# A change to a kernel

A Trainium2 kernel in raw Bass. Each change is traced through the code before it is run; then its result is given, and at the end why.

## The inputs

The reference program's inputs, by name, type and shape:

~~~text
L0_attn_x: float32 [4, 512, 256]
L0_attn_w_qkv: float32 [768, 256]
L0_attn_b_qkv: float32 [768]
L0_attn_w_out: float32 [256, 256]
L0_attn_b_out: float32 [256]
L0_ffn_Wr: float32 [256, 12]
L0_ffn_br: float32 [12]
L0_ffn_w1: float32 [12, 256, 640]
L0_ffn_b1: float32 [12, 640]
L0_ffn_w2: float32 [12, 640, 256]
L0_ffn_b2: float32 [12, 256]
L0_ffn_Wp1: float32 [256, 128]
L0_ffn_bp1: float32 [128]
L0_ffn_Wp2: float32 [128, 1]
L0_ffn_bp2: float32 [1]
~~~

## The kernel

This version passes the check below. Parts that the changes do not touch are left out, as marked.

~~~python
from contextlib import ExitStack
import numpy as np
import concourse.bass as bass
from concourse import mybir
ALU = mybir.AluOpType
ACT = mybir.ActivationFunctionType
AX = mybir.AxisListType
F32 = mybir.dt.float32
F16 = mybir.dt.float16
BF16 = mybir.dt.bfloat16
I32 = mybir.dt.int32
U32 = mybir.dt.uint32
P = 128
B, N, D = 4, 512, 256
T = B * N // P
NC = N // P
E, K, I = 12, 3, 640
KC, IC = D // P, I // P
W = 2
NB = 35
# ... lines 21 to 23 left out
TOKENS = T * P
SPARE = 2 * P
LANES = 2
# ... lines 27 to 31 left out
SLOT = 2 * IC * P
X_SCALE = 1024.0
H_SHIFT = 2.0 ** -14
# ... lines 35 to 73 left out
        self.eng, self.sem, self.n = eng, sem, 0
# ... lines 75 to 77 left out
    def settle(self):
        self.eng.wait_ge(self.sem, self.n)
def build(nc, x, w_qkvT, b_qkv, b_qkT, w_outT, b_out, Wr, br, w1, b1T, w2, b2, Wp1, bp1, Wp2, bp2, cst, dmask,
          xn_dram, sums_dram, out):
    ctx = ExitStack()
    with ctx:
        def sb(name, shape, dt=F32):
            return ctx.enter_context(nc.sbuf_tensor(name, shape, dt))
        def sem(name):
            return ctx.enter_context(nc.semaphore(name))
# ... lines 88 to 91 left out
        X = sb("X", [P, T, D])
# ... lines 93 to 100 left out
        Wp1_s = sb("Wp1_s", [P, KC, P])
        bp1_s = sb("bp1_s", [P, 1])
        Wp2_s = sb("Wp2_s", [P, 1])
        Wp2_b = sb("Wp2_b", [P, P])
        bp2_s = sb("bp2_s", [P, 1])
# ... lines 106 to 108 left out
        ones = sb("ones", [P, P])
        eps = sb("eps", [P, 1])
        ss = sb("ss", [P, E * 2])
        ssb = sb("ssb", [P, E * 2])
        dsc = sb("dsc", [P, E])
        n2 = sb("n2", [P, E * 2])
# ... lines 115 to 121 stand in the diff
        cntm = sb("cntm", [P, E])[:, :]
        eob = sb("eob", [P, NB], I32)
        token = sb("token", [P, NT], I32)
        place = sb("place", [P, NT], I32)
        mv = sb("mv", [P, T, 2])
        rstd = sb("rstd", [P, T])
        stats_next = sb("stats_next", [P, 6])
        mv_next = sb("mv_next", [P, 2])
# ... lines 130 to 136 stand in the diff
            return C[:, o:o + n]
        ident = const("ident")
        AR = 12600
        A = sb("A", [P, AR])
# ... lines 141 to 155 left out
        HF = [carve(W * I) for _ in range(2)]
        HH = [carve(W * I, F16) for _ in range(2)]
        HL = [carve(W * I, F16) for _ in range(2)]
        YO = [carve(W * D) for _ in range(2)]
        temps_at = ASSIGN * NT
        xn_at = temps_at + T * D
        XN = carve(T * D, at=xn_at).rearrange("p (i d) -> p i d", i=T)
        O = XN
        junk = carve(SLOT, BF16, at=AR - SLOT // 2)
        XTH = [carve(2 * D, F16, at=q * 2 * D).rearrange("p (m c) -> p m c", m=2 * KC) for q in range(AHEAD)]
        XTL = [carve(2 * D, F16, at=(q * 2 + 1) * D).rearrange("p (m c) -> p m c", m=2 * KC) for q in range(AHEAD)]
# ... lines 167 to 173 stand in the diff
        r3 = "p (i e) -> p i e"
        stats = sb("stats", [P, T, 6])
        carve(T * 6, at=temps_at)
        CB = A[:, top["at"]:top["at"] + NB * E]
# ... lines 178 to 199 left out
        EWS = carve(T * E)
# ... lines 201 to 228 left out
        S = carve(B * G * P).rearrange("p (b g e) -> p b g e", b=B, g=G)
# ... lines 230 to 242 left out
        bank = [PS[:, i, :] for i in range(8)]
        x_in = [sem(f"x_in{j}") for j in range(NC)]
# ... lines 245 to 252 left out
        scaled = sem("scaled")
# ... lines 254 to 269 left out
        weight_ready = sem("weight_ready")
        counted = sem("counted")
# ... lines 272 to 275 left out
        w_ready = sem("w_ready")
# ... lines 277 to 282 left out
        xl_ready = sem("xl_ready")
        layer1 = sem("layer1")
        relu_done = sem("relu_done")
        hh_ready = sem("hh_ready")
        hl_ready = sem("hl_ready")
# ... lines 288 to 296 stand in the diff
        tail_low = sem("tail_low")
        tail_second = sem("tail_second")
        tail_y = sem("tail_y")
        zeros_ready = sem("zeros_ready")
# ... lines 301 to 303 left out
        pool_psum = sem("pool_psum")
        pool_ready = sem("pool_ready")
        hid_psum = sem("hid_psum")
        hid_ready = sem("hid_ready")
        phi_psum = sem("phi_psum")
        phi_exp = sem("phi_exp")
        x_out = sem("x_out")
        x_new = sem("x_new")
# ... lines 312 to 334 left out
        a_bn = sem("a_bn")
        a_stat = sem("a_stat")
        FREE = 2
# ... lines 338 to 350 stand in the diff
        @block.sync
        def _(sp):
            for j in range(NC):
                sp.dma_start(Xc[:, j], x_t[:, j]).then_inc(x_in[j], 16)
                if j == 1:
                    sp.dma_start(C[:, :], cst).then_inc(small_in, 16)
            sp.dma_start(Wr_s[:, :, :], Wr.rearrange("(k p) e -> p k e", p=P)).then_inc(small_in, 16)
            sp.dma_start(br_s[:, :], bcast_row(br, E)).then_inc(small_in, 16)
            sp.dma_start(b1_s[:, :], b1T).then_inc(small_in, 16)
            sp.dma_start(Wp2_s[:, :], Wp2).then_inc(small_in, 16)
            sp.dma_start(bp2_s[:, :], bcast_row(bp2, 1)).then_inc(small_in, 16)
            sp.dma_start(bp1_s[:, :], bp1.rearrange("(p a) -> p a", a=1)).then_inc(small_in, 16)
            sp.dma_start(Wp1_s[:, :, :], Wp1.rearrange("(k p) j -> p k j", p=P)).then_inc(small_in, 16)
            def store_rows(f):
                for g in range(4):
                    sp.wait_ge(xn_dve, 8 * f + 2 * (g + 1))
                    sp.wait_ge(xn_act, 8 * f + 2 * (g + 1))
                    sp.dma_start(xn_t[:, 4 * g:4 * g + 4, :], XN[:, 4 * g:4 * g + 4, :]).then_inc(xn_stored, 16)
            for e in range(E):
                if e == E // 2:
                    store_rows(0)
                sp.dma_start(W1[:, (e + 1) * SLOT:(e + 2) * SLOT].rearrange("p (k i) -> p k i", k=KC),
                             w1[e].rearrange("(k p) i -> p k i", p=P)).then_inc(w_in[e], 16)
# ... lines 374 to 382 stand in the diff
                step = 0
                def after_a_block():
                    nonlocal step
                    step += 1
                    sp.wait_ge(y_sent[0], 16 * W * step)
                for k in range(KC):
                    rows = w_qkvT[k * P:(k + 1) * P, :]
                    after_a_block()
                    sp.dma_start(wqk_s[:, k, :], rows[:, 0:2 * D]).then_inc(attn_w_in, 16)
                    after_a_block()
                    sp.dma_start(wv_s[:, k, :], rows[:, 2 * D:3 * D]).then_inc(attn_w_in, 16)
                    sp.dma_start(wo_s[:, k, :], w_outT[k * P:(k + 1) * P, :]).then_inc(attn_w_in, 16)
                sp.dma_start(bo_s, bcast_row(b_out, D)).then_inc(attn_w_in, 16)
                sp.dma_start(bv_s, bcast_row(b_qkv[2 * D:3 * D], D)).then_inc(attn_w_in, 16)
                sp.dma_start(bqk_s[:, :], b_qkT).then_inc(attn_w_in, 16)
                for lane in range(LANES):
                    for piece in range(CLEARS):
                        after_a_block()
                        clear_sums(1, lane, piece, CLEARS)
            for f in calls:
                if f == 1:
                    store_rows(1)
                sp.wait_ge(table_psum, f + 1)
                for q in range(2):
                    sp.wait_ge(gathered[q], 16 * W * (TURNS[q] * f + 1))
                sp.dma_start(b2w, b2.rearrange("(a e) h -> a (e h)", a=1).to_broadcast([P, E * D])).then_inc(b2_in, 16)
                if f == 0:
                    sp.wait_ge(zeros_ready, 1)
                    for lane in range(LANES):
# ... lines 412 to 431 stand in the diff
        def _(pool):
            def gather(f, b):
                q = b % 2
                pool.wait_ge(transposed, f * NB + b + 1)
                pool.sem_inc(pool_held, 1)
# ... lines 437 to 442 left out
            def scatter(f, b):
                q = b % 2
                if b >= 2:
                    pool.wait_ge(y_sent[q], landed(f, b))
                    pool.sem_inc(pool_held, 1)
                if b < NB - 1:
                    pool.wait_ge(y_ready, FREE + f * NB + b + 1)
                    pool.sem_inc(pool_held, 1)
                for u in range(W):
                    if b == NB - 1:
                        pool.wait_ge(tail_y, W * f + u + 1)
                        pool.sem_inc(pool_held, 1)
                    at = b * W + u
                    nc.gpsimd.indirect_dma_start(
                        sums_dram[f][q][:, :],
                        bass.IndirectOffsetOnAxis(ap=place[:, at:at + 1], axis=0),
                        YO[q][:, u * D:(u + 1) * D], None, compute_op=ALU.add).then_inc(y_sent[q], 16)
# ... lines 460 to 463 left out
            for f in calls:
# ... lines 465 to 468 left out
                pool.wait_ge(sums_cleared[f], 16 * LANES * (1, CLEARS)[f])
# ... lines 470 to 472 left out
                    scatter(f, b)
                if f == 0:
# ... lines 475 to 481 stand in the diff
                        pool.sem_inc(pool_held, 1)
                        xi = X[:, bass.ds(t, 1), :].rearrange("p a d -> p (a d)")
# ... lines 484 to 492 stand in the diff
        def _(act):
            def square_sum(e, n):
                if n == 0:
                    act.wait_ge(w_in[e], 32)
                if e or n:
                    act.wait_ge(squares, 2 * e + n)
                raw = (W1, W2)[n]
                nc.scalar.activation(junk, raw[:, (e + 1) * SLOT:(e + 2) * SLOT], ACT.Square,
                                     accum_out=ss[:, 2 * e + n:2 * e + n + 1]).then_inc(squares, 1)
# ... lines 502 to 506 left out
            def deviation(n, first=0, end=T):
                act.wait_ge(var_ready, n + 1)
                nc.scalar.activation(rstd[:, first:end], nmr[:, first:end], ACT.Sqrt).then_inc(sd_ready, 1)
# ... lines 510 to 514 left out
            def attention():
                deviation(1, 0, B)
                act.wait_ge(attn_w_in, 16 * 9)
                def normalise(t, b, ahead=True):
# ... lines 519 to 521 left out
                    nc.scalar.activation(XNa[b % 2], X[:, bass.ds(t, 1), :].rearrange("p a d -> p (a d)"),
                                         ACT.Identity, bias=nmr[:, bass.ds(t, 1)],
                                         scale=rstd[:, bass.ds(t, 1)]).then_inc(a_xn, 1)
                def columns(t, b):
                    act.wait_ge(a_tp, t + 3)
                    act.wait_ge(a_kv, t + 1)
                    nc.scalar.copy(XTa[b % 2], bank[4][:, 0:D].rearrange("p (k c) -> p k c", k=KC)).then_inc(a_xt, 1)
                def queries_keys(t):
# ... lines 530 to 532 left out
                    for n, dst in ((0, QR[:, 0]), (2, KT[:, 0]), (1, QR[:, 1]), (3, KT[:, 1])):
                        nc.scalar.activation(dst, bank[4][:, n * P:(n + 1) * P], ACT.Identity,
                                             bias=bqk_s[:, n:n + 1]).then_inc(a_qk, 1)
                def rows_out(t):
                    act.wait_ge(a_pv, t * 2 + 4)
                    act.wait_ge(a_out, t + 1)
                    nc.scalar.copy(AT, bank[6][:, 0:D]).then_inc(a_at, 1)
# ... lines 540 to 558 left out
            def routing(f):
                deviation((T - B + 2) * f)
                for i in range(1, T, 2):
                    nc.scalar.activation(XN[:, i, :], X[:, i, :], ACT.Identity, bias=nmr[:, i:i + 1],
                                         scale=rstd[:, i:i + 1]).then_inc(xn_act, 1)
# ... lines 564 to 566 left out
                for n in range(2):
                    act.wait_ge(diffs_ready, 2 * f + n + 1)
                    src, dst = ((DX, EX), (D3, E3))[n]
                    nc.scalar.activation(dst, src, ACT.Exp).then_inc(exps_ready, 1)
# ... lines 571 to 583 left out
                if f == 0:
                    act.wait_ge(scaled, 1)
                    high_parts(0)
                    for m in range(2):
                        square_sum(9, m)
            def weighted_b2(e):
                nc.scalar.mul(b2w[:, bass.ds(e * D, D)], b2w[:, bass.ds(e * D, D)],
                              wexp[:, bass.ds(e, 1)]).then_inc(b2w_ready, 1)
            def blocks(f):
                def high(b, q):
                    act.wait_ge(transposed, FREE + f * NB + b + 1)
                    act.wait_ge(layer1, f * NB + b + 1)
                    nc.scalar.mul(XH[q], TB, X_SCALE).then_inc(xh_ready, 1)
                def relu(b, q):
# ... lines 598 to 603 stand in the diff
                                                   scale=H_SHIFT)
                    ins.then_inc(relu_done, 1)
                def relu_tail():
# ... lines 607 to 609 left out
                    for p, (start, stop_) in enumerate(TAIL):
                        act.wait_ge(tail_first, len(TAIL) * f + p + 1)
                        for c in range(start, stop_):
                            ins = nc.scalar.activation(HF[0][:, c * W * P:(c + 1) * W * P], hidden(0, c),
                                                       ACT.Relu, bias=b1s[:, bass.ds(e * IC + c, 1)],
                                                       scale=H_SHIFT)
                        ins.then_inc(tail_relu, 1)
                    act.wait_ge(tail_relu, len(TAIL) * (f + 1))
                    act.sem_inc(relu_done, 1)
# ... lines 619 to 634 stand in the diff
                    weighted_b2(2)
                    relu(1, 1)
                    high_parts(3)
                    weighted_b2(3)
                    act.wait_ge(scaled, 2)
                    with act.Fori(1, PREP) as j:
                        for q in range(2):
                            b = j * 2 + q
                            if q:
                                high(j * 2 + 2, 0)
# ... lines 645 to 649 left out
                    first_plain = PREP
                else:
# ... lines 652 to 655 left out
                    act.wait_ge(w_ready, 2)
                    for half in range(2):
                        for m in range(E // 2 * half, E // 2 * (half + 1)):
                            weighted_b2(m)
                        if half == 0:
                            relu(1, 1)
                    first_plain = 1
                with act.Fori(first_plain, (NB - 1) // 2) as j:
                    for q in range(2):
                        high(j * 2 + (q + 1), 1 - q)
# ... lines 666 to 676 stand in the diff
            for f in calls:
                routing(f)
# ... lines 679 to 683 left out
        def _(pe):
            def matmul(out_, l, r, start, stop_):
                return nc.tensor.matmul(out_, l, r, start=start, stop=stop_, skip_group_check=True)
            def norms(half):
                pe.wait_ge(squares, E * (half + 1))
                cols = slice(E * half, E * (half + 1))
                matmul(norm_sums(half), ones[:, :], ss[:, cols], True, False)
                matmul(norm_sums(half), ones[:, :], ssb[:, cols], False, True).then_inc(normed, 1)
            def routing(f):
                if f == 0:
                    matmul(bank[3][:, 0:KC * E], ones[:, :], b1s[:, 0:KC * E], True, True).then_inc(wr_normed, 1)
# ... lines 695 to 720 left out
                matmul(bank[1][:, 256:256 + T * E], ones_h[:, :], M, True, True).then_inc(counted, 1)
# ... lines 722 to 729 left out
            def blocks(f):
                def transposes(b, q):
                    pe.wait_ge(gathered[q], gcount(f, b, q))
                    pe.wait_ge(xl_ready, f * NB + b + 2)
                    for u in range(W):
                        for k in range(KC):
                            ins = nc.tensor.transpose(TB[:, k, u * P:(u + 1) * P],
                                                      XG[q][:, u * D + k * P:u * D + (k + 1) * P], ident)
# ... lines 738 to 744 stand in the diff
                        pe.wait_ge(w_lo, prepared)
                    pe.wait_ge(xl_ready, FREE + f * NB + b + 1)
                    pe.wait_ge(relu_done, f * NB + b + 1)
                    for c in range(IC):
                        dst = hidden(q, c)
                        n = 0
                        for k in range(KC):
                            for part, src in ((0, XH), (0, XL), (1, XH)):
                                w = w1h[:, bass.ds(e * (2 * SLOT) + (part * SLOT + k * I + c * P), P)]
                                ins = matmul(dst, w, src[q][:, k, :], n == 0, n == 5)
# ... lines 755 to 764 stand in the diff
                    pe.wait_ge(hl_ready, FREE + f * NB + b + 1)
                    pe.wait_ge(y_ready, f * NB + b + 2)
                    n = 0
                    for c in range(IC):
                        for part, src in ((0, HH), (0, HL), (1, HH)):
                            w = w2h[:, bass.ds(e * (2 * SLOT) + (part * SLOT + c * D), D)]
                            for u in range(W):
                                ins = matmul(bank[7][:, u * D:(u + 1) * D],
                                             src[q][:, (c * W + u) * P:(c * W + u + 1) * P], w,
                                             n == 0 and u == 0, n == 14)
                            n += 1
                    ins.then_inc(layer2, 1)
# ... lines 777 to 784 stand in the diff
                                pe.wait_ge(tail_low, len(TAIL) * f + c // 2 + 1)
                            for part, src in ((0, HH), (0, HL), (1, HH)):
                                w = w2h[:, bass.ds(e * (2 * SLOT) + (part * SLOT + c * D), D)]
                                ins = matmul(tail_result(u), src[0][:, (c * W + u) * P:(c * W + u + 1) * P], w,
                                             n == 0, n == 14)
# ... lines 790 to 811 stand in the diff
                            first(j * 2 + (u + 1), 1 - u, j * 8 + (4 * u + 12))
# ... lines 813 to 820 stand in the diff
                        first(j * 2 + (u + 1), 1 - u)
                        second(j * 2 + u, u)
                transposes(NB - 1, 0)
                first(NB - 2, 1)
                second(NB - 3, 0)
                first(NB - 1, 0, tail=True)
                second(NB - 2, 1)
                second_tail()
            def gcount(f, b, q):
# ... lines 830 to 855 stand in the diff
                    pe.wait_ge(a_xn, t + 1)
                    pe.wait_ge(a_qk, t * 4 + 1)
                    for k in range(KC):
                        ins = nc.tensor.transpose(bank[4][:, k * P:(k + 1) * P], XNa[b % 2][:, k * P:(k + 1) * P],
                                                  ident)
# ... lines 861 to 876 left out
                def scores(t, g):
# ... lines 878 to 880 left out
                    for s in range(2):
                        q = (QE, QO)[s]
                        for r in range(4):
                            rows = slice(32 * r, 32 * r + 32)
# ... lines 885 to 939 left out
            pe.sem_inc(a_tp, 2)
            pe.sem_inc(a_kv, 2)
            pe.sem_inc(a_sc, 1)
            pe.sem_inc(a_pv, 2)
            pe.sem_inc(a_out, 1)
            pe.sem_inc(transposed, FREE)
            pe.sem_inc(layer1, FREE)
            pe.sem_inc(layer2, FREE)
# ... lines 948 to 954 left out
        @block.vector
        def _(dve):
# ... lines 957 to 972 stand in the diff
                v.tensor_scalar(bp2_s[:, :], bp2_s[:, :], -1.0, None, ALU.mult)
                step(v.tensor_tensor(b1s[:, :], b1_s[:, :], b1_s[:, :], ALU.mult))
                step(v.tensor_copy(Wp2_b[:, :], Wp2_s[:, :].to_broadcast([P, P])))
                step.settle()
                step(v.tensor_reduce(ssb[:, :].rearrange("p (e n) -> p e n", n=2)[:, :, 0],
                                     b1s[:, :].rearrange("p (e c) -> p e c", c=IC), AX.X, ALU.add))
# ... lines 979 to 981 left out
            def power_of_two(norm2, cols, scale, inverse):
# ... lines 983 to 991 left out
                half = ibits[:, cols] if cols.stop - cols.start == 1 else ibits[:, cols].rearrange(
# ... lines 993 to 996 left out
            def router_weights():
# ... lines 998 to 1011 left out
                dve.sem_inc(wr_ready, 1)
            def scales(half):
# ... lines 1014 to 1016 left out
                dve.wait_ge(normed, half + 1)
                power_of_two(norm_sums(half), cols, iscl[:, es, 0:2], iscl[:, es, 2:4])
                v.tensor_scalar(wscale[:, es, :].bitcast(I32), iscl[:, es, :], 23, None,
                                ALU.logical_shift_left).then_inc(scaled, 1)
            def low_parts(e):
                v = nc.vector
                for n, (raw, cut) in enumerate(((W1, w1h), (W2, w2h))):
                    dve.wait_ge(w_hi, e * 2 + (n + 1))
                    dve.wait_ge(w_lo, e * 4 + (2 * n + 2))
                    for piece in range(2):
                        at = piece * (SLOT // 2)
                        v.scalar_tensor_tensor(cut[:, bass.ds(e * (2 * SLOT) + (SLOT + at), SLOT // 2)],
                                               raw[:, bass.ds(e * SLOT + (SLOT + at), SLOT // 2)],
                                               scale_of(e, n),
                                               cut[:, bass.ds(e * (2 * SLOT) + at, SLOT // 2)],
                                               ALU.mult, ALU.subtract).then_inc(w_lo, 1)
            def bias_scales(half):
                v = nc.vector
                es = slice(E // 2 * half, E // 2 * (half + 1))
                dve.wait_ge(scaled, half + 1)
# ... lines 1037 to 1044 left out
            def block_scales(es):
                step(nc.vector.tensor_tensor(wsc[:, es], wexp[:, es], dsc[:, es], ALU.mult))
                step.settle()
            def row_stats(n, first, end, measured=None):
                v = nc.vector
                if measured is None:
                    measured = stats
                    for i in range(first, end):
                        if n == 0 and i % B == 0:
                            dve.wait_ge(x_in[i // B], 16)
                        step(v.bn_stats(stats[:, i, :], X[:, i, :]))
                    step.settle()
                for i in range(first, end):
                    step(v.bn_aggr(mv[:, i, :], measured[:, i, :]))
                step.settle()
                v.tensor_scalar(nmr[:, first:end], mv[:, first:end, 1], EPS, None, ALU.add).then_inc(var_ready, 1)
                if n == 0:
                    set_up_tables()
                dve.wait_ge(sd_ready, n + 1)
                step(v.reciprocal(rstd[:, first:end], rstd[:, first:end]))
                step.settle()
                v.scalar_tensor_tensor(nmr[:, first:end], mv[:, first:end, 0], -1.0, rstd[:, first:end], ALU.mult,
                                       ALU.mult).then_inc(rstd_ready, 1)
                dve.wait_ge(rstd_ready, n + 1)
            def routing(f):
# ... lines 1070 to 1122 left out
                dve.wait_ge(counted, 2 * f + 1)
# ... lines 1124 to 1191 left out
                step(v.tensor_reduce(S3, E3, AX.X, ALU.add))
                step.settle()
                step(v.reciprocal(RS3, S3))
                step.settle()
                step(v.tensor_tensor(EW, E3, RS3.unsqueeze(2).to_broadcast([P, T, K]), ALU.mult))
                step.settle()
                step(v.tensor_tensor(OWv, OHv, EW.unsqueeze(3).to_broadcast([P, T, K, E]), ALU.mult))
                step.settle()
                v.tensor_reduce(EWS.rearrange(r3, i=T), OWv.rearrange("p i k e -> p i e k"), AX.X,
# ... lines 1201 to 1215 stand in the diff
                                           ALU.subtract).then_inc(xl_ready, 1)
                def split(b, q):
                    dve.wait_ge(relu_done, FREE + f * NB + b + 1)
# ... lines 1219 to 1222 left out
                def weigh(b, q):
                    e = dve.value_load(eob[0:1, bass.ds(b, 1)], min_val=0, max_val=E - 1)
                    dve.wait_ge(layer2, FREE + f * NB + b + 1)
                    if not isinstance(b, int) or b >= 2:
                        dve.wait_ge(y_sent[q], sent(f, b, q))
# ... lines 1228 to 1231 left out
                    ins.then_inc(y_ready, 1)
                def split_tail():
                    dve.wait_ge(layer2, f * NB + NB - 1 + 1)
                    for p, (start, stop_) in enumerate(TAIL):
                        cols = slice(start * W * P, stop_ * W * P)
                        dve.wait_ge(tail_relu, len(TAIL) * f + p + 1)
                        v.tensor_copy(HH[0][:, cols], HF[0][:, cols]).then_inc(tail_high, 1)
                        dve.wait_ge(tail_high, len(TAIL) * f + p + 1)
                        v.tensor_tensor(HL[0][:, cols], HF[0][:, cols], HH[0][:, cols],
                                        ALU.subtract).then_inc(tail_low, 1)
                    dve.wait_ge(tail_low, len(TAIL) * (f + 1))
                    dve.sem_inc(hh_ready, 1)
                    dve.sem_inc(hl_ready, 1)
                def weigh_tail():
                    b = NB - 1
                    e = dve.value_load(eob[0:1, b:b + 1], min_val=0, max_val=E - 1)
                    dve.wait_ge(y_sent[0], sent(f, b, 0))
                    for u in range(W):
                        dve.wait_ge(tail_second, W * f + u + 1)
                        v.scalar_tensor_tensor(YO[0][:, u * D:(u + 1) * D], tail_result(u), wsc[:, bass.ds(e, 1)],
                                               b2w[:, bass.ds(e * D, D)], ALU.mult, ALU.add).then_inc(tail_y, 1)
# ... lines 1253 to 1261 stand in the diff
                    if f == 0 and u == 0:
                        scales(1)
                    if f == 0:
                        low_parts(u + 2)
# ... lines 1266 to 1272 left out
                first_plain = 1
                if f == 0:
# ... lines 1275 to 1281 left out
                    first_plain = PREP
# ... lines 1283 to 1293 left out
                weigh_tail()
            def sent(f, b, q):
                base = 16 * W * f * TURNS[q]
# ... lines 1297 to 1337 stand in the diff
                dve.wait_ge(dmask_in, 16)
                def queries(t):
                    for g in range(G):
# ... lines 1341 to 1350 left out
                def values_keys(t):
                    dve.wait_ge(a_kv, t + 3)
                    dve.wait_ge(a_pv, t * 2 + 2)
                    v.tensor_tensor(V2m[:, :, 0:4:3, :], bank[5][:, 0:D].rearrange("p (q s d) -> p q s d", s=2, d=HD),
                                    bv_s.rearrange("p (q s d) -> p q s d", s=2, d=HD), ALU.add).then_inc(a_ve, 1)
                    v.tensor_tensor(KD, bank[5][:, D:2 * D], const("decay_k"), ALU.mult).then_inc(a_kd, 1)
                def state(t, b):
                    dve.wait_ge(a_st, t + 1)
                    v.tensor_tensor(TMP, bank[7][:, 0:G * P].rearrange("p (g e) -> p g e", g=G),
                                    const("diag").unsqueeze(1).to_broadcast([P, G, P]), ALU.mult).then_inc(a_tmp, 1)
# ... lines 1361 to 1365 left out
                def residual(t):
# ... lines 1367 to 1369 left out
                    v.tensor_tensor(xi, bank[7][:, D:2 * D], xi, ALU.add).then_inc(a_x, 1)
                    dve.wait_ge(a_x, t + 2)
                    v.bn_stats(stats[:, bass.ds(t, 1), :].rearrange("p a s -> p (a s)"), xi).then_inc(a_bn, 1)
                def stats_ahead(t):
                    col = bass.ds(t + B, 1)
                    flat = "p a s -> p (a s)"
                    v.bn_stats(stats_next[:, :], X[:, col, :].rearrange(flat)).then_inc(a_stat, 1)
                    dve.wait_ge(a_stat, t * 3 + 1)
                    dve.sem_inc(dve_held, 1)
                    v.bn_aggr(mv_next[:, :], stats_next[:, :]).then_inc(a_stat, 1)
                    dve.wait_ge(a_stat, t * 3 + 2)
                    v.tensor_scalar(nmr[:, col], mv_next[:, 1:2], EPS, None, ALU.add).then_inc(var_ready, 1)
                def scales_ahead(t):
                    col = bass.ds(t + B, 1)
                    dve.wait_ge(sd_ready, t + 3)
                    v.reciprocal(rstd[:, col], rstd[:, col]).then_inc(a_stat, 1)
# ... lines 1386 to 1409 left out
            dve.sem_inc(a_p, 1)
            dve.sem_inc(a_kd, 1)
            dve.sem_inc(a_qd, 1)
            dve.sem_inc(a_s, 4)
            dve.sem_inc(a_x, 1)
            dve.sem_inc(w_lo, 4)
            dve.sem_inc(xl_ready, FREE)
# ... lines 1417 to 1434 left out
def program(a, bacc):
# ... lines 1436 to 1450 left out
    sums_dram = [[nc.dram_tensor(f"expert_sums{f}_{lane}", (TOKENS + SPARE, D), F32, kind="Internal").ap()
# ... lines 1452 to 1455 left out
~~~

## The check

Each version is built for the chip and then run in the instruction-level simulator with its race detector on. The run must end, and the outputs must be finite and agree with the reference within bounds. A version can fail by a data race, a semaphore race, a deadlock, NaN or inf, wrong values, a read of memory that it has not written, or a refusal by the build. The simulator fills memory that was never written with NaN and refuses most reads of bytes that still belong to an earlier tile. The race detector takes semaphore waits and drains, with what follows from them, as order. Queue order serves between TensorE's matmuls and transposes, except in the row-tile case below; on another engine it does not order a compute instruction's write after an earlier compute instruction's read, whatever the distance. It also counts as data races, when nothing orders them, two engines on one PSUM bank and 32-partition quadrant, reads included; two matmuls from different row tiles of one tiling mode into one bank and quadrant; and two Pool instructions in which different Q7 cores both read or both write the same 16 partitions, the cores being counted from each operand's start partition. A wait on an engine's compute instruction covers its earlier compute instructions. Most reads of SBUF or PSUM bytes last written under another tensor's name are refused, padding included.

## Change 1, to the kernel above

~~~diff
--- before.py
+++ after.py
@@ -115,7 +115,6 @@
         ibits = sb("ibits", [P, E * 2], I32)
         ihalf = sb("ihalf", [P, E * 2], I32)
         iscl = sb("iscl", [P, E, 4], I32)
-        zeros = sb("zeros", [P, P])
         wscale = sb("wscale", [P, E, 4])
         wsc = sb("wsc", [P, E])
         wexp = sb("wexp", [P, E])
@@ -130,7 +129,6 @@
         nmr = sb("nmr", [P, T])
         gate = sb("gate", [P, B])
         pooled = sb("pooled", [P, KC * B])
-        of_batch = sb("of_batch", [P, B, B])
         phid = sb("phid", [P, B])
         def const(name):
             o, n = CONST[name]
@@ -167,7 +165,9 @@
         OHB = carve(ASSIGN * NT, F16, at=0).rearrange("p (a n) -> p a n", a=ASSIGN)
         O2 = A[:, bufs_at:bufs_at + T * D].rearrange("p (i d) -> p i d", i=T)
         assert bufs_at + T * D <= xn_at
-        pooled_rows = A[0:B, 0:D]
+        ZW = 384
+        zeros = A[:, xn_at + T * D:xn_at + T * D + ZW]
+        assert xn_at + T * D + ZW <= AR - SLOT // 2
         OHA = carve(ASSIGN * P, F16, at=xn_at).rearrange("p (a n) -> p a n", a=ASSIGN)
         OHR = [carve(GROUP * NT, F16).rearrange("p (a n) -> p a n", a=GROUP) for _ in range(2)]
         assert top["at"] <= AR - SLOT // 2
@@ -288,9 +288,8 @@
         layer2 = sem("layer2")
         y_ready = sem("y_ready")
         y_sent = [sem(f"y_sent{q}") for q in range(2)]
-        sums_in = [[sem(f"sums_in{lane}_{c}") for c in range(NC)] for lane in range(LANES)]
-        ones_ready = sem("ones_ready")
-        pool_turned = sem("pool_turned")
+        sums_in = [[sem(f"sums_in{lane}_{b}") for b in range(B)] for lane in range(LANES)]
+        batch_added = sem("batch_added")
         tail_first = sem("tail_first")
         tail_relu = sem("tail_relu")
         tail_high = sem("tail_high")
@@ -338,13 +337,16 @@
         TURNS = ((NB + 1) // 2, NB // 2)
         CLEARS = 6
         PREP = (E - 2) // 2
+        LAST = [(b, slice(0, NC)) for b in range(B - 1)] + [(B - 1, slice(0, NC // 2)), (B - 1, slice(NC // 2, NC))]
         TAIL = ((0, 2), (2, 4), (4, IC))
         block = ctx.enter_context(nc.Block())
         x_t = x.rearrange("b (c p) d -> p c b d", p=P)
         out_t = out.rearrange("b (c p) d -> p c b d", p=P)
         Xc = X[:, :, :].rearrange("p (c b) d -> p c b d", b=B)
         xn_t = xn_dram.rearrange("(i p) d -> p i d", p=P)
-        sums_t = [[s[0:TOKENS, :].rearrange("(i p) d -> p i d", p=P) for s in lanes] for lanes in sums_dram]
+        sums_t = [[s[0:TOKENS, :].rearrange("(c b p) d -> p c b d", p=P, b=B) for s in lanes] for lanes in sums_dram]
+        Ob = O.rearrange("p (c b) d -> p c b d", b=B)
+        O2b = O2.rearrange("p (c b) d -> p c b d", b=B)
         calls = (0, 1)
         def bcast_row(ap, n):
             return ap.rearrange("(a n) -> a n", a=1).to_broadcast([P, n])
@@ -374,9 +376,9 @@
                 sp.dma_start(W2[:, (e + 1) * SLOT:(e + 2) * SLOT].rearrange("p (c h) -> p c h", c=IC),
                              w2[e].rearrange("(c p) h -> p c h", p=P)).then_inc(w_in[e], 16)
             def clear_sums(f, lane, piece, pieces):
-                rows = sums_dram[f][lane].rearrange("(p r) (h d) -> p (r h) d", p=P, d=P)
+                rows = sums_dram[f][lane].rearrange("(p r) d -> p (r d)", p=P).rearrange("p (n d) -> p n d", d=ZW)
                 n = rows.shape[1] // pieces
-                sp.dma_start(rows[:, n * piece:n * (piece + 1)], zeros[:, :].unsqueeze(1).to_broadcast([P, n, P])
+                sp.dma_start(rows[:, n * piece:n * (piece + 1)], zeros.unsqueeze(1).to_broadcast([P, n, ZW])
                              ).then_inc(sums_cleared[f], 16)
             def load_between_blocks():
                 sp.wait_ge(w_lo, 4 + 4 * E)
@@ -412,20 +414,16 @@
                         clear_sums(0, lane, 0, 1)
                     load_between_blocks()
                 sp.wait_ge(hl_ready, FREE + NB * (f + 1))
-                for lane, into in ((1, O2), (0, O)):
-                    sp.wait_ge(y_sent[lane], 16 * W * TURNS[lane] * (f + 1))
-                    for c in range(NC):
-                        tiles = slice(c * B, (c + 1) * B)
-                        sp.dma_start(into[:, tiles, :], sums_t[f][lane][:, tiles, :]).then_inc(sums_in[lane][c], 16)
+                sp.wait_ge(y_sent[1], 16 * W * TURNS[1] * (f + 1))
+                for b in range(B):
+                    sp.dma_start(O2b[:, :, b], sums_t[f][1][:, :, b]).then_inc(sums_in[1][b], 16)
                 if f == 0:
                     sp.wait_ge(x_new, B)
                     sp.dma_start(dmask_s, dmask).then_inc(dmask_in, 16)
-            for b in range(B):
-                for half in range(2):
-                    chunks = slice(half * NC // 2, (half + 1) * NC // 2)
-                    sp.wait_ge(x_new, 2 * B + 2 * b + half + 1)
-                    sp.dma_start(out_t[:, chunks, b], Xc[:, chunks, b]).then_inc(x_out, 16)
-            sp.wait_ge(x_out, 32 * B)
+            for n, (b, chunks) in enumerate(LAST):
+                sp.wait_ge(x_new, B + n + 1)
+                sp.dma_start(out_t[:, chunks, b], Xc[:, chunks, b]).then_inc(x_out, 16)
+            sp.wait_ge(x_out, 16 * len(LAST))
         def scale_of(e, n):
             return wscale[:, bass.ds(e, 1), n:n + 1].rearrange("p a b -> p (a b)")
         @block.gpsimd
@@ -475,7 +473,6 @@
                     pool.wait_ge(x_new, B)
                     nc.gpsimd.memset(V2, 0.0)
                     nc.gpsimd.memset(S, 0.0).then_inc(a_s0, 1)
-                    pool.wait_ge(x_new, 2 * B)
                     pool.wait_ge(attn_w_in, 16 * 9)
                     with pool.Fori(0, T) as t:
                         pool.wait_ge(a_xn, t + 1)
@@ -484,9 +481,9 @@
                         nc.gpsimd.tensor_tensor(xi, xi, bo_s, ALU.add).then_inc(a_xb, 1)
         TB = bank[6].rearrange("p (k t) -> p k t", k=KC)
         def norm_sums(half):
-            return bank[6][:, E * half:E * (half + 1)]
+            return (bank[6][:, 0:E], bank[2][:, W * P:W * P + E])[half]
         def tail_result(u):
-            return bank[7 - u][:, 0:D]
+            return bank[6 + u][:, 0:D]
         def hidden(q, c):
             return bank[3 * q + c // 2][:, c % 2 * W * P:(c % 2 + 1) * W * P]
         @block.scalar
@@ -598,6 +595,8 @@
                     e = act.value_load(eob[0:1, bass.ds(b, 1)], min_val=0, max_val=E - 1)
                     act.wait_ge(layer1, FREE + f * NB + b + 1)
                     act.wait_ge(hl_ready, f * NB + b + 1)
+                    if isinstance(b, int) and b == 0:
+                        act.wait_ge(counted, 2 * f + 2)
                     for c in range(IC):
                         ins = nc.scalar.activation(HF[q][:, c * W * P:(c + 1) * W * P], hidden(q, c),
                                                    ACT.Relu, bias=b1s[:, bass.ds(e * IC + c, 1)],
@@ -619,16 +618,16 @@
                 high(0, 0)
                 first_plain = 0
                 if f == 0:
-                    high(1, 1)
                     high_parts(1)
                     for m in range(2):
                         square_sum(10, m)
+                    high(1, 1)
                     relu(0, 0)
+                    for m in range(2):
+                        square_sum(11, m)
+                    high(2, 0)
                     act.wait_ge(b2_in, 16)
                     act.wait_ge(w_ready, 1)
-                    high(2, 0)
-                    for m in range(2):
-                        square_sum(11, m)
                     weighted_b2(0)
                     weighted_b2(1)
                     high_parts(2)
@@ -666,11 +665,20 @@
                         relu(j * 2 + q, q)
                 relu_tail()
             def combine(f):
-                act.wait_ge(hid_psum, f + 1)
-                nc.scalar.activation(phid[:, :], bank[2][:, 0:B], ACT.Relu, bias=bp1_s[:, :]).then_inc(hid_ready, 1)
-                act.wait_ge(phi_psum, f + 1)
-                nc.scalar.activation(gate[:, :], bank[3][:, 0:B], ACT.Exp, bias=bp2_s[:, :],
-                                     scale=-1.0).then_inc(phi_exp, 1)
+                for q in range(2):
+                    act.wait_ge(y_sent[q], 16 * W * TURNS[q] * (f + 1))
+                for b in range(B):
+                    act.dma_start(Ob[:, :, b], sums_t[f][0][:, :, b]).then_inc(sums_in[0][b], 16)
+                for b in range(B):
+                    n = B * f + b + 1
+                    act.wait_ge(pool_psum, n)
+                    nc.scalar.copy(pooled[:, KC * b:KC * (b + 1)], bank[b][:, 0:KC]).then_inc(pool_ready, 1)
+                    act.wait_ge(hid_psum, n)
+                    nc.scalar.activation(phid[:, b:b + 1], bank[4 + b % 2][:, 0:1], ACT.Relu, bias=bp1_s[:, :],
+                                         scale=1.0 / N).then_inc(hid_ready, 1)
+                    act.wait_ge(phi_psum, n)
+                    nc.scalar.activation(gate[:, b:b + 1], bank[6 + b % 2][:, 0:1], ACT.Exp, bias=bp2_s[:, :],
+                                         scale=-1.0).then_inc(phi_exp, 1)
             act.sem_inc(relu_done, FREE)
             act.sem_inc(a_at, 1)
             act.sem_inc(a_qk, 1)
@@ -738,7 +746,7 @@
                     ins.then_inc(transposed, 1)
                 def expert_weights():
                     pe.wait_ge(weight_ready, f + 1)
-                    matmul(bank[2][:, 0:T * E], ones[:, :], EWS, True, True).then_inc(counted, 1)
+                    matmul(bank[7][:, 0:T * E], ones[:, :], EWS, True, True).then_inc(counted, 1)
                 def first(b, q, prepared=None, tail=False):
                     e = pe.value_load(eob[0:1, bass.ds(b, 1)], min_val=0, max_val=E - 1)
                     if prepared is not None:
@@ -755,10 +763,7 @@
                                 n += 1
                         if tail and c + 1 in (TAIL[0][1], TAIL[1][1], TAIL[2][1]):
                             ins.then_inc(tail_first, 1)
-                    if tail:
-                        pe.wait_ge(tail_first, len(TAIL) * (f + 1))
-                        pe.sem_inc(layer1, 1)
-                    else:
+                    if not tail:
                         ins.then_inc(layer1, 1)
                 def second(b, q):
                     e = pe.value_load(eob[0:1, bass.ds(b, 1)], min_val=0, max_val=E - 1)
@@ -777,8 +782,9 @@
                 def second_tail():
                     b = NB - 1
                     e = pe.value_load(eob[0:1, b:b + 1], min_val=0, max_val=E - 1)
-                    pe.wait_ge(y_ready, f * NB + b + 2)
                     for u in range(W):
+                        if u == 1:
+                            pe.wait_ge(y_ready, f * NB + b + 2)
                         n = 0
                         for c in range(IC):
                             if u == 0 and c % 2 == 0:
@@ -790,22 +796,25 @@
                                 n += 1
                         ins.then_inc(tail_second, 1)
                     pe.wait_ge(tail_second, W * (f + 1))
+                    pe.sem_inc(layer1, 1)
                     pe.sem_inc(layer2, 1)
                 transposes(0, 0)
+                first(0, 0, (8, None)[f])
                 expert_weights()
                 transposes(1, 1)
-                first_plain = 0
-                if f == 0:
-                    first(0, 0, 8)
-                    for b in range(2):
-                        transposes(b + 2, b)
-                        first(b + 1, 1 - b, 4 * b + 12)
-                        if b == 0:
-                            pe.wait_ge(xl_ready, FREE + 3)
-                            norms(1)
-                        second(b, b)
-                        if b == 0:
-                            pe.wait_ge(scaled, 2)
+                first(1, 1, (12, None)[f])
+                if f == 0:
+                    pe.wait_ge(relu_done, FREE + 1)
+                    norms(1)
+                transposes(2, 0)
+                second(0, 0)
+                transposes(3, 1)
+                if f == 0:
+                    pe.wait_ge(scaled, 2)
+                first(2, 0, (16, None)[f])
+                second(1, 1)
+                first_plain = 1
+                if f == 0:
                     with pe.Fori(1, PREP) as j:
                         for u in range(2):
                             transposes(j * 2 + (u + 2), u)
@@ -813,8 +822,6 @@
                             second(j * 2 + u, u)
                     pe.wait_ge(w_lo, 4 + 4 * E)
                     first_plain = PREP
-                else:
-                    first(0, 0)
                 with pe.Fori(first_plain, (NB - 3) // 2) as j:
                     for u in range(2):
                         transposes(j * 2 + (u + 2), u)
@@ -830,26 +837,21 @@
                 base = 16 * W * (f * TURNS[q] + 1)
                 return (b - q) // 2 * 16 * W + base if isinstance(b, int) else (b - q) * (8 * W) + base
             def combine(f):
-                if f == 0:
-                    pe.wait_ge(ones_ready, B)
-                for lane, sums in ((1, O2), (0, O)):
+                for b in range(B):
+                    n = B * f + b + 1
+                    pe.wait_ge(batch_added, n)
                     for c in range(NC):
-                        pe.wait_ge(sums_in[lane][c], 16 * (f + 1))
-                        for b in range(B):
-                            ins = matmul(bank[1][0:B, 0:D], of_batch[:, b, :], sums[:, c * B + b, :],
-                                         lane == 1 and c == 0 and b == 0, lane == 0 and c == NC - 1 and b == B - 1)
-                        ins.then_inc(pool_psum, 1)
-                pe.wait_ge(pool_turned, 2 * f + 1)
-                for k in range(KC):
-                    ins = nc.tensor.transpose(bank[4][:, k * B:(k + 1) * B], pooled_rows[:, k * P:(k + 1) * P],
-                                              ident[0:B, 0:B])
-                ins.then_inc(pool_turned, 1)
-                pe.wait_ge(pool_ready, f + 1)
-                for k in range(KC):
-                    ins = matmul(bank[2][:, 0:B], Wp1_s[:, k, :], pooled[:, k * B:(k + 1) * B], k == 0, k == KC - 1)
-                ins.then_inc(hid_psum, 1)
-                pe.wait_ge(hid_ready, f + 1)
-                matmul(bank[3][:, 0:B], Wp2_b[:, :], phid[:, :], True, True).then_inc(phi_psum, 1)
+                        for k in range(KC):
+                            ins = matmul(bank[b][:, k:k + 1], Ob[:, c, b, k * P:(k + 1) * P], ones[:, 0:1],
+                                         c == 0 and k == 0, c == NC - 1)
+                    ins.then_inc(pool_psum, 1)
+                    pe.wait_ge(pool_ready, n)
+                    for k in range(KC):
+                        ins = matmul(bank[4 + b % 2][:, 0:1], Wp1_s[:, k, :], pooled[:, KC * b + k:KC * b + k + 1],
+                                     k == 0, k == KC - 1)
+                    ins.then_inc(hid_psum, 1)
+                    pe.wait_ge(hid_ready, n)
+                    matmul(bank[6 + b % 2][:, 0:1], Wp2_b[:, :], phid[:, b:b + 1], True, True).then_inc(phi_psum, 1)
             def attention():
                 pe.wait_ge(attn_w_in, 16 * 9)
                 def columns(t, b):
@@ -957,16 +959,12 @@
             step = Chain(dve, dve_steps)
             def set_up_tables():
                 v = nc.vector
-                v.memset(zeros[:, :], 0.0).then_inc(zeros_ready, 1)
+                v.memset(zeros, 0.0).then_inc(zeros_ready, 1)
                 v.memset(ssb[:, :], 0.0).then_inc(zeros_ready, 1)
                 dve.wait_ge(zeros_ready, 2)
                 dve.wait_ge(small_in, 16 * 8)
                 v.memset(ones[:, :], 1.0)
                 v.memset(ones_h[:, :], 1.0)
-                v.memset(of_batch[:, :, :], 0.0).then_inc(zeros_ready, 1)
-                dve.wait_ge(zeros_ready, 3)
-                for b in range(B):
-                    v.memset(of_batch[:, b, b:b + 1], 1.0).then_inc(ones_ready, 1)
                 v.tensor_copy(tri_h[:, :], const("tri"))
                 v.tensor_copy(iota_h[:, :], const("iota_p"))
                 v.memset(eps[:, :], EPS)
@@ -1201,15 +1199,16 @@
                                 ALU.add).then_inc(weight_ready, 1)
                 if f == 0:
                     low_parts(0)
-                dve.wait_ge(counted, 2 * f + 2)
-                step(v.tensor_reduce(wexp[:, :], bank[2][:, 0:T * E].rearrange("p (i e) -> p e i", e=E), AX.X,
-                                     ALU.add))
-                step.settle()
-                v.tensor_tensor(wexp[:, :], wexp[:, :], cntm, ALU.mult).then_inc(w_ready, 1)
             def blocks(f):
                 v = nc.vector
-                dve.wait_ge(w_ready, f + 1)
-                block_scales((slice(0, E // 2), slice(0, E))[f])
+                def expert_weights():
+                    dve.wait_ge(counted, 2 * f + 2)
+                    step(v.tensor_reduce(wexp[:, :], bank[7][:, 0:T * E].rearrange("p (i e) -> p e i", e=E), AX.X,
+                                         ALU.add))
+                    step.settle()
+                    v.tensor_tensor(wexp[:, :], wexp[:, :], cntm, ALU.mult).then_inc(w_ready, 1)
+                    dve.wait_ge(w_ready, f + 1)
+                    block_scales((slice(0, E // 2), slice(0, E))[f])
                 def low(b, q):
                     dve.wait_ge(xh_ready, f * NB + b + 1)
                     v.scalar_tensor_tensor(XL[q], TB, X_SCALE, XH[q], ALU.mult,
@@ -1253,9 +1252,10 @@
                     dve.wait_ge(tail_y, W * (f + 1))
                     dve.sem_inc(y_ready, 1)
                 low(0, 0)
+                if f == 0:
+                    low_parts(1)
                 low(1, 1)
-                if f == 0:
-                    low_parts(1)
+                expert_weights()
                 split(0, 0)
                 for u in range(2):
                     low(u + 2, u)
@@ -1297,41 +1297,35 @@
                 return (b - q) // 2 * 16 * W + base if isinstance(b, int) else (b - q) * (8 * W) + base
             def combine(f):
                 v = nc.vector
-                Oc = O.rearrange("p (c b) d -> p c (b d)", c=NC)
-                O2c = O2.rearrange("p (c b) d -> p c (b d)", c=NC)
-                for c in range(NC):
+                def added(b):
                     for lane in range(LANES):
-                        dve.wait_ge(sums_in[lane][c], 16 * (f + 1))
-                    dve.wait_ge(pool_psum, 2 * NC * f + NC + c + 1)
-                    v.tensor_tensor(Oc[:, c], Oc[:, c], O2c[:, c], ALU.add)
-                v.tensor_scalar(pooled_rows[:, :], bank[1][0:B, 0:D], 1.0 / N, None, ALU.mult).then_inc(pool_turned, 1)
-                dve.wait_ge(pool_turned, 2 * f + 2)
-                v.tensor_copy(pooled[:, :], bank[4][:, 0:KC * B]).then_inc(pool_ready, 1)
-                dve.wait_ge(phi_exp, f + 1)
-                step(v.tensor_scalar(gate[:, :], gate[:, :], 1.0, None, ALU.add))
-                step.settle()
-                step(v.reciprocal(gate[:, :], gate[:, :]))
-                step.settle()
-                step(v.tensor_scalar(gate[:, :], gate[:, :], 0.7, None, ALU.is_gt))
-                step.settle()
-                step(v.tensor_scalar(gate[:, :], gate[:, :], -0.4, 0.5, ALU.mult, ALU.add))
-                step.settle()
-                Ob = O.rearrange("p (c b) d -> p c b d", b=B)
-                def update(chunks, b):
-                    v.scalar_tensor_tensor(Xc[:, chunks, b], Ob[:, chunks, b], gate[:, b:b + 1], Xc[:, chunks, b],
-                                           ALU.mult, ALU.add).then_inc(x_new, 1)
-                def updated(chunks, count):
-                    for b in range(B):
-                        update(chunks, b)
-                    dve.wait_ge(x_new, count)
-                if f == 0:
-                    updated(slice(0, 1), B)
-                    row_stats(1, 0, B)
-                    updated(slice(1, NC), 2 * B)
-                else:
-                    for b in range(B):
-                        for half in range(2):
-                            update(slice(half * NC // 2, (half + 1) * NC // 2), b)
+                        dve.wait_ge(sums_in[lane][b], 16 * (f + 1))
+                    v.tensor_tensor(Ob[:, :, b], Ob[:, :, b], O2b[:, :, b], ALU.add).then_inc(batch_added, 1)
+                def gated(b):
+                    g = gate[:, b:b + 1]
+                    dve.wait_ge(phi_exp, B * f + b + 1)
+                    step(v.tensor_scalar(g, g, 1.0, None, ALU.add))
+                    step.settle()
+                    step(v.reciprocal(g, g))
+                    step.settle()
+                    step(v.tensor_scalar(g, g, 0.7, -0.4, ALU.is_gt, ALU.mult))
+                    step.settle()
+                    step(v.tensor_scalar(g, g, 0.5, None, ALU.add))
+                    step.settle()
+                    for chunks in ([slice(0, NC)] if f == 0 else [c for n, c in LAST if n == b]):
+                        v.scalar_tensor_tensor(Xc[:, chunks, b], Ob[:, chunks, b], g, Xc[:, chunks, b],
+                                               ALU.mult, ALU.add).then_inc(x_new, 1)
+                    if f == 0:
+                        dve.wait_ge(x_new, b + 1)
+                        step(v.bn_stats(stats[:, b, :], X[:, b, :]))
+                added(0)
+                for b in range(B):
+                    if b + 1 < B:
+                        added(b + 1)
+                    gated(b)
+                if f == 0:
+                    step.settle()
+                    row_stats(1, 0, B, measured=stats)
             def attention():
                 v = nc.vector
                 dve.wait_ge(a_s0, 1)
~~~

### Trace

1. Hunks in diff order.
 - `zeros` and `of_batch` lose their own SBUF. `zeros` becomes 384 words of `A` after `XN`.
 - `sums_in` is now per lane and batch; `batch_added` is new; `ones_ready` and `pool_turned` go.
 - `LAST`, `Ob`, `O2b` and a new `sums_t` view appear; `clear_sums` uses rows of `ZW`.
 - SP loads only lane 1. Final stores follow `LAST`. Pool loses the wait on `x_new` 2B.
 - `norm_sums(1)` moves to bank 2, and `tail_result` swaps banks 6 and 7.
 - `relu(0)` waits on `counted`; ACT work is reordered; ACT `combine` loads lane 0 and copies per batch.
 - PE: `EWS` sums go to bank 7, the prologue is reordered, the `layer1` tail increment moves, and pooling is per batch.
 - DVE: table setup is shorter, `expert_weights` moves into blocks, and `combine` is per batch.

2. Extent of `zeros`. NT = 70 and ASSIGN = 48, inferred from the block and choice counts, give `temps_at` = 3360, `xn_at` = 7456 and `XN` end = 11552. `zeros` is 11552..11936. `AR - SLOT // 2` = 11960, so the assertion holds and `junk` starts above it. Each partition owns 2304/128·256 = 4608 words = 12 rows of 384; one piece takes 12 and six pieces take 2 each. The whole DRAM tensor is covered.

3. Does something overwrite `zeros` before the f = 1 clears finish? `OHA` ends at 7456 + 3072 = 10528. The two `OHR` tiles add 70·GROUP words, and GROUP is left out. Up to 14 they stay below 11552; 16 would overlap. The printed lines do not show an overlap. Attention weights are loaded only after `sp.wait_ge(w_lo, 4 + 4 * E)`, the point where raw W1/W2 are dead, which suggests they live there. `V2` and `S` are cleared after `x_new` B, later than these clears. Open only on GROUP.

4. Does the wait `zeros_ready` ≥ 1 prove the memset? It is the first increment and the `ssb` memset is second on the same engine, so a wait covers it. The removed third increment had only its own wait among printed lines.

5. PE prologue, f = 0. `first(0,0,8)` needs `w_lo` 8 (initial 4 plus `low_parts(0)`) and `xl_ready` 3 (`low(0)`). `high(0)` needs `transposed` 3 and `layer1` 1. These are available. `expert_weights` then raises `counted` to 2. `transposes(1)` needs `xl_ready` 3. ACT does `high_parts(1)` before `high(1,1)`, and DVE does `low(0)`, `low_parts(1)`, `low(1)` in matching order. `first(1,1,12)` proceeds.

6. Is there a cycle at `norms(1)`? PE waits for `relu_done` 3. `relu(0)` needs `layer1` 3, `hl_ready` 1 and `counted` 2, all earlier. `square_sum(11)` then gives `squares` 24. `transposes(2)` lets `high(2)` and `low(2)` run. `scales(1)` needs `normed` 2, already issued. `second(0)` needs `hl_ready` 3 from `split(0)`, which precedes `scales(1)`. `first(2,0,16)` needs `high_parts(2)`, which follows `w_ready` 1 from DVE's `expert_weights`, which precedes `split(0)`. `second(1)` needs `relu(1)` and `weigh(0)`. No cycle.

7. Bank 2: `norm_sums(1)` is columns 256..268, while `hidden(0,4)` is 0..256. `start=True` clears the bank's bits, but `relu(0)` has finished reading. DVE reads it before raising `scaled` to 2, and `first(2)` waits for that. `relu(1)` uses banks 3 to 5. No collision.

8. Bank 7: DVE reduces `bank[7][:, 0:T * E]` and settles before `split(0)`. `second(0)` waits for that split's `hl_ready`. Earlier DVE users are covered by `weight_ready`.

9. Moved read of `EWS`: `relu(0)` may overlay it, and `counted` 2f+2 now guards that write. `low(0)` and `low(1)` now precede DVE's wait; does `XL` overlap `EWS`? The carve of `XL` is left out. `XH[0]` was already written unguarded there, so only `XL` is new. `HF[1]` is safe through `layer1` of block 1, issued after the `EWS` matmul.

10. Tail. `tail_result(0)` is bank 6, whose last readers `high(34)` and `low(34)` precede `first(34)` through `xl_ready`. Bank 7 for u = 1 waits for `y_ready` f·35+36, so `weigh(33)` has read it. `layer1` is incremented after `tail_second`, hence after every matmul increment. The next call's `high(0)` needs 36, reached by 2+34 already. No printed line waits for the late one within the call.

11. Loads. SP keeps `hl_ready` and `y_sent[1]` before `O2`. ACT waits for both lanes' totals before writing `O`. Both wait on full multiples of 16, which the Trainium skill's DMA page requires for landed data. Tile index c·B+b matches `(c b p)`.

12. Pooling. Per batch, `Ob` [128,128] times `ones[:, 0:1]` gives a [128,1] column for each k. Only c = 0, k = 0 starts. The Trainium skill's PSUM page says a non-start matmul overwrites where the bit is clear, so column 1's first write lands correctly and c = 1..3 add. The 1/N moves into ReLU's scale, before the bias, giving the same value. `pooled` column KC·b+k matches both uses.

13. Reuse of banks: pool uses bank b; hidden uses 4, 5, 4, 5; phi uses 6, 7, 6, 7. For b = 2, PE writes bank 4 after `pool_ready` 3, which follows ACT's read for b = 0. The same wait covers phi bank 6. DVE reads none of them.

14. DVE `combine`: `added(b)` waits for both lanes; `gated(b)` reads `Ob` after `phi_exp`, which chains back through PE's wait on `batch_added`. Gate columns are disjoint, with each step settled. `(g > 0.7)·-0.4`, then +0.5, equals the old two instructions. At f = 0 each update covers all chunks, then waits `x_new` b+1 before `bn_stats`. The settle precedes `bn_aggr` over 0..B.

15. Consumers of `x_new`: B now means all of X is updated and all DVE reads of `O2` and `b2w` are done, so Pool's memsets and `dmask` are safe. Stores wait 5, 6, 7, 8, 9; `LAST` has five entries and `x_out` ends at 80. All match.

16. Nothing printed fails. The riskiest new access is the `zeros` slice inside `A`, held clear of `XN` and `junk` by its placement and `assert xn_at + T * D + ZW <= AR - SLOT // 2`, with the unseen GROUP and the `XL` carve as residual doubt. The forecast is a pass.

Verdict before the run: it passes the check (chance of passing: 77 in 100).

### Result

The version passed the check. It also gave the right result on a Trainium2 chip.

## Why change 1 passed

A near version failed with a data race:

~~~text
RaceCondition: Single-core race (core 0)
WRITE(A) without proper synchronization with prior op READ(A) which is PE instruction #188, but this WRITE is only synchronized with PE instructions through #187.
Prior Instruction I-3097 :  PE Matmult wait:S[weight_ready]>=1 out=[dt.float32@PS_set+3584:[[4096, 128], [1, 192]]] in=[dt.float32@A_set+6096:[[12600, 128], [1, 192]], dt.float32@ones_set:[[128, 128], [1, 128]]] start_tensor_calc=True stop_tensor_calc=True tile_size=(128, 128) tile_position=(0, 0)  update:S[counted]++1
[cut]
~~~

From that version to this one:

~~~diff
--- before.py
+++ after.py
@@ -596,4 +596,6 @@
                     act.wait_ge(layer1, FREE + f * NB + b + 1)
                     act.wait_ge(hl_ready, f * NB + b + 1)
+                    if isinstance(b, int) and b == 0:
+                        act.wait_ge(counted, 2 * f + 2)
                     for c in range(IC):
                         ins = nc.scalar.activation(HF[q][:, c * W * P:(c + 1) * W * P], hidden(q, c),
@@ -799,6 +801,6 @@
                 transposes(0, 0)
                 first(0, 0, (8, None)[f])
+                expert_weights()
                 transposes(1, 1)
-                expert_weights()
                 first(1, 1, (12, None)[f])
                 if f == 0:
~~~

The easiest place to break was the `EWS` scratch in `A`. The change moves `first(0, 0, ...)` ahead of `expert_weights()`, so `relu(0, 0)`'s wait on `layer1` no longer covers the matmul that reads `EWS`. Two lines keep order: `act.wait_ge(counted, 2 * f + 2)` before block 0's `relu`, and `expert_weights()` placed ahead of `transposes(1, 1)`. The second makes `high(1, 1)`'s wait on `transposed`, and `low(1, 1)` behind it, cover that read.

The near version had neither. Its message names instruction #188, the matmul into offset 3584 (bank 7), which reads 192 words of `A` from 6096 and increments `counted`. The write to `A` was ordered only through #187, by that version's order likely the last transpose of block 1. The message is cut before the writer. Likely it is `relu(0, 0)`, which follows `high(1, 1)` on ACT, or else `high(1, 1)` or `low(1, 1)`. Each of the two lines alone was not run.

The deciding rule comes from the check and message: a write needs a wait that covers the earlier read by another engine, directly or through a chain of waits, and a wait on an engine's compute instruction covers, of that engine's compute instructions, only that one and earlier ones. Before the change, `first(0, 0)` came after `expert_weights()`, so `layer1` gave `relu(0, 0)` this order.

The trace in hindsight. The forecast was right. Step 9 decided it: it names the `counted` guard and the matmul order for `HF[1]`. Recounted: 11552, 11936 and 11960 in `A`; 12 rows of 384; `squares` 24; stores waiting on 5 to 9; `x_out` 80. Step 9 left all of `XL` open, but `XL[1]` is closed by printed code: `low(1, 1)` follows `high(1, 1)`, whose `transposed` wait comes after the `EWS` matmul. Only `XL[0]` stayed open. Step 2 rested on inferred constants, step 3 on the unseen GROUP and weight placement, step 9 on the unseen `XL` carve. The clean run settles that no unordered `XL[0]` write met `EWS`, and that any overlap with `zeros` did no detected harm.

To carry over. When a producer that others wait on is moved ahead of a scratch-reading matmul, list every later writer that may overlay the scratch and check that its wait, or the chain of waits behind it, now reaches that matmul or a later compute instruction on the same engine.
